# A change to a kernel

A Trainium2 kernel in raw Bass. Each change is traced through the code before it is run; then its result is given, and at the end why.

## The inputs

From the reference program:

~~~python
kernel_name = 'mk_seq_preln_d1_jaxref_r8_e61fa3'
~~~

The reference program's inputs, by name, type and shape:

~~~text
L0_attn_chunk: float32 [16, 512, 128]
L0_attn_Wq: float32 [128, 128]
L0_attn_bq: float32 [128]
L0_attn_Wk: float32 [128, 128]
L0_attn_bk: float32 [128]
L0_attn_Wv: float32 [128, 128]
L0_attn_bv: float32 [128]
L0_attn_Wo: float32 [128, 128]
L0_attn_bo: float32 [128]
L0_ffn_gate_w: float32 [8, 128]
L0_ffn_gate_b: float32 [8]
L0_ffn_w1: float32 [8, 256, 128]
L0_ffn_b1: float32 [8, 256]
L0_ffn_w3: float32 [8, 256, 128]
L0_ffn_b3: float32 [8, 256]
L0_ffn_w2: float32 [8, 128, 128]
L0_ffn_b2: float32 [8, 128]
L0_ffn_sw1: float32 [256, 128]
L0_ffn_sb1: float32 [256]
L0_ffn_sw3: float32 [256, 128]
L0_ffn_sb3: float32 [256]
L0_ffn_sw2: float32 [128, 128]
L0_ffn_sb2: float32 [128]
~~~

## The kernel

This version passes the check below. Lines that stand in the diff are not repeated here, as marked.

~~~python
from contextlib import ExitStack
import concourse.bass as bass
from concourse import mybir
F32 = mybir.dt.float32
F32R = mybir.dt.float32r
ACT = mybir.ActivationFunctionType
ALU = mybir.AluOpType
AX_X = mybir.AxisListType.X
P = 128
D = 128
TOK = 512
CH = TOK // P
NR = 8
NE = NR + 1
# ... lines 15 to 20 stand in the diff
def block_kernel(nc, x_in, w_up, w_down, attn_w, cols, rows, gate_w, b2rows, out):
# ... lines 22 to 27 stand in the diff
        def bank(name):
            return ctx.enter_context(nc.psum_tensor(name, [P, TOK], F32))
        def sem(name):
            return ctx.enter_context(nc.semaphore(name))
        up_f32 = sb("up_f32", [P, NE, 4, P])
        down_f32 = sb("down_f32", [P, NE, D])
        up_hi, up_lo = sb("up_hi", [P, NE, 4, P], F32R), sb("up_lo", [P, NE, 4, P], F32R)
        down_hi, down_lo = sb("down_hi", [P, NE, D], F32R), sb("down_lo", [P, NE, D], F32R)
        attn_sb = sb("attn_sb", [P, 4, P])
        wov = sb("wov", [P, D])
        bvo = sb("bvo", [P, D])
        bv_wide = sb("bv_wide", [P, P])
        col = sb("col", [P, N_COL])
# ... lines 41 to 52 stand in the diff
        stats1, mv1 = sb("stats1", [P, CH, 6]), sb("mv1", [P, 6, CH])
        stats2, mv2 = sb("stats2", [P, CH, 6]), sb("mv2", [P, 6, CH])
        var1, rstd1 = sb("var1", [P, CH]), sb("rstd1", [P, CH])
        var2, rstd2 = sb("var2", [P, CH]), sb("rstd2", [P, CH])
        xn = sb("xn", [P, CH, D])
        xnT = sb("xnT", [P, TOK])
        q_exp, q_relu, qf = sb("q_exp", [P, TOK]), sb("q_relu", [P, TOK]), sb("qf", [P, TOK])
        k_exp, k_relu, kf = sb("k_exp", [P, TOK]), sb("k_relu", [P, TOK]), sb("kf", [P, TOK])
        v1 = sb("v1", [P, CH, D + 1])
        a_diag = sb("a_diag", [P, CH, P])
        a_off = sb("a_off", [P, 6, P])
        x_bo = sb("x_bo", [P, CH, D])
        den, rden = sb("den", [P, CH]), sb("rden", [P, CH])
        y_sb = [sb(f"y_sb{i}", [P, CH, D]) for i in range(2)]
        yn = sb("yn", [P, CH, D])
        ynT_hi = [sb(f"ynT_hi{i}", [P, TOK], F32R) for i in range(2)]
        ynT_lo = [sb(f"ynT_lo{i}", [P, TOK], F32R) for i in range(2)]
        r_max, r_lg, r_ex = sb("r_max", [P, CH]), sb("r_lg", [P, CH, NR]), sb("r_ex", [P, CH, NR])
        r_sum, r_inv, r_sc = sb("r_sum", [P, CH]), sb("r_inv", [P, CH]), sb("r_sc", [P, CH, NR])
        r_b, r_m = sb("r_b", [P, CH, NR]), sb("r_m", [P, 2, CH])
# ... lines 73 to 85 stand in the diff
        act_lo = [sb(f"act_lo{i}", [P, TOK], F32R) for i in range(2)]
        ffT = sb("ffT", [P, TOK])
# ... lines 88 to 94 stand in the diff
        x_loaded = [sem("x_loaded0"), sem("x_loaded1")]
        o_stored = [sem("o_stored0"), sem("o_stored1")]
        pool_const, dve_const = sem("pool_const"), sem("dve_const")
        w_hi_done, w_lo_done = sem("w_hi_done"), sem("w_lo_done")
        wov_mm, wov_ready = sem("wov_mm"), sem("wov_ready")
        ln1_step, ln2_step, route_step, den_step = (sem("ln1_step"), sem("ln2_step"),
                                                    sem("route_step"), sem("den_step"))
        rstd1_done, rstd2_done = sem("rstd1_done"), sem("rstd2_done")
        xn_ready, t1_done, xnT_ready = sem("xn_ready"), sem("t1_done"), sem("xnT_ready")
        q_mm, k_mm, v_mm = sem("q_mm"), sem("k_mm"), sem("v_mm")
        q_read, k_read = sem("q_read"), sem("k_read")
        qk_ready, v_ready = sem("qk_ready"), sem("v_ready")
        diag_mm, off_mm, off2_mm = sem("diag_mm"), sem("off_mm"), sem("off2_mm")
        diag_ready, off_ready, off2_ready = sem("diag_ready"), sem("off_ready"), sem("off2_ready")
        xbo_ready, num_mm, y_ready = sem("xbo_ready"), sem("num_mm"), sem("y_ready")
        yn_ready, t2_done = sem("yn_ready"), sem("t2_done")
        ynT_hi_ready, ynT_lo_ready = sem("ynT_hi_ready"), sem("ynT_lo_ready")
        gate_mm, lg_ready, ex_ready = sem("gate_mm"), sem("lg_ready"), sem("ex_ready")
# ... lines 113 to 119 stand in the diff
        OFF = [(0, 1), (0, 2), (0, 3), (2, 3), (1, 2), (1, 3)]
        def walk(eng, body):
            body(-2, -1, 0, False, False, False, True)
            body(-1, -1, 1, False, False, True, True)
            body(0, 0, 0, True, False, True, True)
            with eng.Fori(0, (NB - 4) // 2) as i:
                body(2 * i + 1, i, 1, True, True, True, True)
                body(2 * i + 2, i + 1, 0, True, True, True, True)
            body(NB - 3, (NB - 3) // 2, 1, True, True, True, True)
            body(NB - 2, (NB - 2) // 2, 0, True, True, True, False)
            body(NB - 1, (NB - 1) // 2, 1, True, True, False, False)
            body(NB, NB // 2, 0, False, True, False, False)
        block = ctx.enter_context(nc.Block())
        @block.sync
        def _(sp):
            sp.dma_start(x_sb[0][:], x_b[0]).then_inc(x_loaded[0], 16)
            sp.dma_start(col[:], cols).then_inc(c_loaded, 16)
# ... lines 137 to 148 stand in the diff
                if old:
                    sp.wait_ge(o_ready, n)
                    sp.dma_start(out_b[n - 1], o_sb[1 - par][:]).then_inc(o_stored[1 - par], 16)
            walk(sp, body)
            for i in range(2):
                sp.wait_ge(o_stored[i], 16 * (NB // 2))
        @block.scalar
        def _(act_e):
            def split_hi(e):
                act_e.wait_ge(w_loaded[e], 32)
                act_e.activation(up_hi[:, e], up_f32[:, e], ACT.Copy).then_inc(w_hi_done, 1)
                act_e.activation(down_hi[:, e], down_f32[:, e], ACT.Copy).then_inc(w_hi_done, 1)
            act_e.wait_ge(wov_mm, 1)
            act_e.activation(wov[:], at_bank[1][:, 0:D], ACT.Copy).then_inc(wov_ready, 1)
            act_e.activation(bvo[:], at_bank[1][:, D:2 * D], ACT.Copy).then_inc(wov_ready, 1)
            def body(n, h, par, ff, old, late, early):
                m = n + 1
                for e in range(NE):
                    u, r = 9 * n + e, (par + e) % 2
                    if ff:
# ... lines 169 to 178 stand in the diff
                    if late and e == 2:
                        act_e.wait_ge(off2_mm, m + 1)
                        act_e.activation(a_off[:, 4:6], at_bank[0][:, 0:2 * P].rearrange("p (k t) -> p k t", t=P),
                                         ACT.Copy).then_inc(off2_ready, 1)
                    if old and e == 2:
# ... lines 184 to 190 stand in the diff
                        act_e.wait_ge(t1_done, m + 2)
                        act_e.activation(xnT[:], at_bank[0][:], ACT.Copy).then_inc(xnT_ready, 1)
                    if ff and e > 0 or old and e == 0:
                        act_e.wait_ge(act_ready, u)
                        if not (isinstance(u, int) and u < 3):
                            act_e.wait_ge(down_done, u - 2)
                        act_e.activation(act_hi[1 - r][:], act[1 - r][:], ACT.Copy).then_inc(act_hi_ready, 1)
                    if ff:
                        act_e.wait_ge(h_ready, 4 * u + 3)
                        act_e.activation(h3_sb[r][1][:], h_bank[2][:], ACT.Identity,
                                         bias=col[:, 4 * e + 2:4 * e + 3]).then_inc(h3_copied, 1)
# ... lines 202 to 214 stand in the diff
                        act_e.wait_ge(k_mm, m + 2)
                        act_e.activation(k_exp[:], at_bank[0][:], ACT.Exp,
                                         bias=col[:, C_BK:C_BK + 1]).then_inc(k_read, 1)
                        act_e.activation(q_relu[:], at_bank[1][:], ACT.Relu,
                                         bias=col[:, C_BQ:C_BQ + 1]).then_inc(q_read, 1)
                        act_e.activation(k_relu[:], at_bank[0][:], ACT.Relu,
                                         bias=col[:, C_BK:C_BK + 1]).then_inc(k_read, 1)
                    if isinstance(n, int) and n == -1:
                        split_hi(e)
            walk(act_e, body)
        @block.vector
        def _(dve):
            def chunk_bc(small):
                return small.unsqueeze(2).to_broadcast([P, CH, NR])
            def norm_stats(src, stats, mv, var, step, m, x_wait=None):
                if x_wait is not None:
                    dve.wait_ge(*x_wait)
                for c in range(CH):
                    i = dve.bn_stats(stats[:, c], src[:, c])
                i.then_inc(step, 1)
                dve.wait_ge(step, LN_STEPS * m + 1)
                dve.tensor_tensor(mv[:, 0], stats[:, :, 1], stats[:, :, 4], ALU.add)
                dve.tensor_tensor(mv[:, 1], stats[:, :, 1], stats[:, :, 4], ALU.subtract)
                dve.tensor_tensor(mv[:, 2], stats[:, :, 2], stats[:, :, 5], ALU.add).then_inc(step, 1)
                dve.wait_ge(step, LN_STEPS * m + 2)
                dve.tensor_scalar(mv[:, 3], mv[:, 0], 0.5, None, ALU.mult)
                dve.scalar_tensor_tensor(mv[:, 4], mv[:, 1], 0.25, mv[:, 1], ALU.mult, ALU.mult).then_inc(step, 1)
                dve.wait_ge(step, LN_STEPS * m + 3)
                dve.tensor_scalar(mv[:, 5], mv[:, 4], LN_EPS, None, ALU.add).then_inc(step, 1)
                dve.wait_ge(step, LN_STEPS * m + 4)
                dve.scalar_tensor_tensor(var[:], mv[:, 2], 1.0 / D, mv[:, 5], ALU.mult, ALU.add).then_inc(step, 1)
            def normalize(dst, src, mv, rstd, ready):
                for c in range(CH):
                    i = dve.tensor_scalar(dst[:, c], src[:, c], mv[:, 3, c:c + 1], rstd[:, c:c + 1],
                                          ALU.subtract, ALU.mult)
                i.then_inc(ready, 1)
# ... lines 251 to 274 stand in the diff
                    link(dve.tensor_tensor(r_w[:, k], r_eq[:, k], rank[:].unsqueeze(1).to_broadcast([P, CH, NR]), ALU.mult))
                    link(dve.reduce_max(r_f[:, k], r_w[:, k], AX_X))
                    link(dve.tensor_tensor(r_oh[:, k], r_w[:, k], chunk_bc(r_f[:, k]), ALU.is_equal))
                if not second:
                    dve.wait_ge(ex_ready, m + 1)
                    link(dve.reduce_sum(r_sum[:], r_ex[:], AX_X))
                    link(dve.reciprocal(r_inv[:], r_sum[:]))
                    link(dve.tensor_tensor(r_sc[:], r_ex[:], chunk_bc(r_inv[:]), ALU.mult))
                    link(dve.tensor_tensor(r_b[:], r_sc[:], row[:, D:D + NR].unsqueeze(1).to_broadcast([P, CH, NR]), ALU.add))
                    best(0, r_b)
                    assert step[0] == 10
                else:
# ... lines 287 to 315 stand in the diff
                            dve.wait_ge(num_mm, 2 * m + g + 1)
                            dve.tensor_scalar(den[:, 2 * g:2 * g + 2], o[:, :, D], DEN_EPS, None, ALU.add).then_inc(den_step, 1)
                            dve.wait_ge(den_step, 4 * m + 2 * g + 1)
                            dve.reciprocal(rden[:, 2 * g:2 * g + 2], den[:, 2 * g:2 * g + 2]).then_inc(den_step, 1)
                            dve.wait_ge(den_step, 4 * m + 2 * g + 2)
                            for c in range(2):
# ... lines 322 to 338 stand in the diff
                        dve.scalar_tensor_tensor(gate_act[r][:], h_bank[1][:], col[:, 4 * e + 1:4 * e + 2],
                                                 h3_sb[r][0][:], ALU.add, ALU.mult).then_inc(h_used, 1)
                    if ff and e > 0 or old and e == 0:
                        dve.wait_ge(lin_ready, u)
                        if e == 1:
                            dve.wait_ge(glu_ready, u)
                            if not (isinstance(u, int) and u < 3):
                                dve.wait_ge(act_lo_ready, u - 2)
                            src = glu
                        else:
                            dve.wait_ge(gluw_ready, NR * n + (e - 1 if e else 0))
                            src = glu_w
                        dve.scalar_tensor_tensor(act[1 - r][:], lin[1 - r][:], 1.0, src[1 - r][:],
                                                 ALU.add, ALU.mult).then_inc(act_ready, 1)
                    if ff:
                        dve.wait_ge(h_used, 2 * u + 1)
                        dve.tensor_scalar(gate_act[r][:], gate_act[r][:], LIMIT, None, ALU.min).then_inc(ga_ready, 1)
                        dve.wait_ge(h3_copied, 2 * u + 2)
# ... lines 357 to 378 stand in the diff
            walk(dve, body)
        @block.gpsimd
        def _(pool):
            def ones_where_zero(t, base, pattern, chan, count):
                pool.wait_ge(pool_const, count)
                pool.affine_select(out=t, in_=t, compare_op=ALU.not_equal, fill=1.0, base=base,
                                   pattern=pattern, channel_multiplier=chan).then_inc(pool_const, 1)
# ... lines 386 to 396 stand in the diff
                               pattern=[[1, P]], channel_multiplier=-1).then_inc(pool_const, 1)
            def rsqrt(var, rstd, step, count, done):
                pool.wait_ge(step, count)
                pool.tensor_tensor(rstd[:], var[:], minus_half[:], ALU.pow).then_inc(done, 1)
            def body(n, h, par, ff, old, late, early):
                m = n + 1
                for e in range(NE):
                    u, r = 9 * n + e, (par + e) % 2
                    if ff and e > 0 or old and e == 0:
                        pool.wait_ge(act_hi_ready, u)
                        pool.tensor_tensor(act_lo[1 - r][:], act[1 - r][:], act_hi[1 - r][:].bitcast(F32),
                                           ALU.subtract).then_inc(act_lo_ready, 1)
                    if late and e == 2:
                        if isinstance(n, int) and n == -1:
                            pool.wait_ge(c_loaded, 64)
                        if not (isinstance(m, int) and m < 1):
                            pool.wait_ge(y_ready, 4 * m)
                        pool.tensor_tensor(x_bo[:], x_sb[1 - par][:], row[:, 0:D].unsqueeze(1).to_broadcast([P, CH, D]),
# ... lines 415 to 425 stand in the diff
                        pool.tensor_tensor(up_lo[:, e], up_f32[:, e], up_hi[:, e].bitcast(F32), ALU.subtract).then_inc(w_lo_done, 1)
                        pool.tensor_tensor(down_lo[:, e], down_f32[:, e], down_hi[:, e].bitcast(F32), ALU.subtract).then_inc(w_lo_done, 1)
            walk(pool, body)
        @block.tensor
        def _(pe):
            def three(out_ap, w_hi, w_lo, x_hi, x_lo, start=True, stop=True):
                pe.matmul(out_ap, w_hi, x_hi, start=start, stop=False)
                pe.matmul(out_ap, w_hi, x_lo, start=False, stop=False)
                return pe.matmul(out_ap, w_lo, x_hi, start=False, stop=stop)
            def transposes(dst, src):
                for c in range(CH):
                    i = pe.transpose(dst[:, c * P:(c + 1) * P], src(c), ident[:])
                return i
            pe.wait_ge(aw_loaded, 16)
            pe.wait_ge(dve_const, 1)
            pe.matmul(at_bank[1][:, 0:D], attn_sb[:, 2], attn_sb[:, 3], start=True, stop=True)
# ... lines 442 to 473 stand in the diff
                m = n + 1
                for e in range(NE):
                    u = 9 * n + e
                    first = isinstance(u, int) and u == 0
                    if ff:
                        if e == 0:
                            pe.wait_ge(ynT_hi_ready, n + 1)
                            pe.wait_ge(ynT_lo_ready, n + 1)
                        if isinstance(n, int) and n == 0:
                            pe.wait_ge(w_lo_done, 2 * e + 2)
                        for k in range(4):
                            if not first:
# ... lines 486 to 514 stand in the diff
                        down(n - 1, 1 - par, NE - 2 + e)
                    if late and e == 0:
                        pe.wait_ge(qk_ready, 2 * m + 2)
# ... lines 518 to 528 stand in the diff
                        i.then_inc(off2_mm, 1)
                    if late and e == 2:
                        pe.wait_ge(off_ready, m + 1)
                        pe.wait_ge(off2_ready, m + 1)
                        for c in range(CH):
                            dst = at_bank[1 - c // 2][:, (c % 2) * (D + 1):(c % 2 + 1) * (D + 1)]
                            for s in range(c + 1):
                                w = a_diag[:, c] if s == c else a_off[:, OFF.index((s, c))]
# ... lines 537 to 547 stand in the diff
                        if late:
# ... lines 549 to 555 stand in the diff
                        if isinstance(n, int) and n == -2:
# ... lines 557 to 563 stand in the diff
                                          start=True, stop=True)
                        i.then_inc(v_mm, 1)
            walk(pe, body)
def kernel(**inputs):
    import numpy as _np
    import concourse.bacc as _bacc
    from concourse import mybir as _mybir
    from concourse.bass_utils import run_bass_kernel_spmd as _run
    a = {k: _np.asarray(v) for k, v in inputs.items()}
    ffn, attn = "L0_ffn_", "L0_attn_"
    x = a[attn + "chunk"]
    def up(name):
        w = _np.concatenate([a[ffn + "s" + name][None], a[ffn + name]])
        return w.reshape(w.shape[0], -1, 2, w.shape[2]).transpose(3, 0, 2, 1)
    def up_bias(name):
        b = _np.concatenate([a[ffn + "s" + name][None], a[ffn + name]])
        return b.reshape(b.shape[0], -1, 2).transpose(1, 0, 2)
    w_up = _np.stack([up("w3"), up("w1")], axis=3).reshape(128, 9, 4, 128)
    b_up = _np.stack([up_bias("b3"), up_bias("b1")], axis=3).reshape(128, 36)
    w_down = _np.concatenate([a[ffn + "sw2"][None], a[ffn + "w2"]]).transpose(2, 0, 1)
    attn_w = _np.stack([a[attn + "Wq"].T, a[attn + "Wk"].T, a[attn + "Wv"], a[attn + "Wo"].T], axis=1)
    cols = _np.concatenate([b_up] + [a[k][:, None] for k in (attn + "bq", attn + "bk", attn + "bv", ffn + "sb2")], axis=1)
    rows = _np.broadcast_to(_np.concatenate([a[attn + "bo"], a[ffn + "gate_b"]])[None], (128, 136))
# ... lines 587 to 593 stand in the diff
    args = [nc.dram_tensor(k, v.shape, _mybir.dt.from_np(v.dtype), kind="ExternalInput").ap()
            for k, v in arrays.items()]
    args.append(nc.dram_tensor("out", arrays["in_x"].shape, _mybir.dt.float32, kind="ExternalOutput").ap())
    block_kernel(nc, *args)
    r = _run(nc, [arrays], core_ids=[0])
    return r.results[0]["out"].reshape(x.shape)
~~~

## The check

Each version is built for the chip and then run in the instruction-level simulator with its race detector on. The run must end, and the outputs must be finite and agree with the reference within bounds. A version can fail by a data race, a semaphore race, a deadlock, NaN or inf, wrong values, a read of memory that it has not written, or a refusal by the build. The simulator fills memory that was never written with NaN and refuses most reads of bytes that still belong to an earlier tile. The race detector takes semaphore waits and drains, with what follows from them, as order. Queue order serves between TensorE's matmuls and transposes, except in the row-tile case below; on another engine it does not order a compute instruction's write after an earlier compute instruction's read, whatever the distance. It also counts as data races, when nothing orders them, two engines on one PSUM bank and 32-partition quadrant, reads included; two matmuls from different row tiles of one tiling mode into one bank and quadrant; and two Pool instructions in which different Q7 cores both read or both write the same 16 partitions, the cores being counted from each operand's start partition. A wait on an engine's compute instruction covers its earlier compute instructions. Most reads of SBUF or PSUM bytes last written under another tensor's name are refused, padding included.

## Change 1, to the kernel above

~~~diff
--- before.py
+++ after.py
@@ -15,6 +15,7 @@
 LIMIT = 7.0
 LN_EPS = 1e-5
 DEN_EPS = 1e-6
+ROUTE_STEPS = 17
 LN_STEPS = 5
 BIG = 1e30
 C_BUP, C_BQ, C_BK, C_BV, C_SB2, N_COL = 0, 4 * NE, 4 * NE + 1, 4 * NE + 2, 4 * NE + 3, 4 * NE + 4
@@ -22,6 +23,7 @@
     NB = x_in.shape[0] // TOK
     x_b = x_in.rearrange("(b c p) d -> b p c d", c=CH, p=P)
     out_b = out.rearrange("(b c p) d -> b p c d", c=CH, p=P)
+    cw_dram = nc.dram_tensor("cw_dram", [2, NR, TOK], F32, kind="Internal").ap()
     with ExitStack() as ctx:
         def sb(name, shape, dt=F32):
             return ctx.enter_context(nc.sbuf_tensor(name, shape, dt))
@@ -41,12 +43,9 @@
         row = sb("row", [P, D + NR])
         gate_f32 = sb("gate_f32", [P, NR])
         gate_hi, gate_lo = sb("gate_hi", [P, NR], F32R), sb("gate_lo", [P, NR], F32R)
-        b2_f32 = sb("b2_f32", [2 * NR, D])
-        b2_hi, b2_lo = sb("b2_hi", [2 * NR, D], F32R), sb("b2_lo", [2 * NR, D], F32R)
+        b2_sb = sb("b2_sb", [NR, D])
         ident = sb("ident", [P, P])
         causal = sb("causal", [P, P])
-        pick_f32 = sb("pick_f32", [2 * NR, NR, P])
-        pick = sb("pick", [2 * NR, NR, P], F32R)
         rank = sb("rank", [P, NR])
         minus_half = sb("minus_half", [P, CH])
         x_sb = [sb(f"x_sb{i}", [P, CH, D]) for i in range(2)]
@@ -73,13 +72,12 @@
         r_eq, r_w = sb("r_eq", [P, 2, CH, NR]), sb("r_w", [P, 2, CH, NR])
         r_f, r_oh = sb("r_f", [P, 2, CH]), sb("r_oh", [P, 2, CH, NR])
         r_b2, r_sel, r_cw = sb("r_b2", [P, CH, NR]), sb("r_sel", [P, CH, NR]), sb("r_cw", [P, CH, NR])
-        cw_parts = sb("cw_parts", [P, CH, 2 * NR], F32R)
-        cwT = [sb(f"cwT{i}", [2 * NR, TOK], F32R) for i in range(2)]
+        cwT = [sb(f"cwT{i}", [NR, TOK]) for i in range(2)]
+        cw_wide = sb("cw_wide", [P, NR, TOK])
         h3_sb = [[sb(f"h3_sb{i}{h}", [P, TOK]) for h in "gl"] for i in range(2)]
         gate_act = [sb(f"gate_act{i}", [P, TOK]) for i in range(2)]
         lin = [sb(f"lin{i}", [P, TOK]) for i in range(2)]
         glu = [sb(f"glu{i}", [P, TOK]) for i in range(2)]
-        cw_wide = [sb(f"cw_wide{i}", [P, TOK]) for i in range(2)]
         glu_w = [sb(f"glu_w{i}", [P, TOK]) for i in range(2)]
         act = [sb(f"act{i}", [P, TOK]) for i in range(2)]
         act_hi = [sb(f"act_hi{i}", [P, TOK], F32R) for i in range(2)]
@@ -88,7 +86,7 @@
         o_sb = [sb(f"o_sb{i}", [P, CH, D]) for i in range(2)]
         h_bank = [bank(f"h_bank{k}") for k in range(4)]
         ff_bank = bank("ff_bank")
-        cw_bank = bank("cw_bank")
+        misc_bank = bank("misc_bank")
         at_bank = [bank(f"at_bank{k}") for k in range(2)]
         w_loaded = [sem(f"w_loaded{e}") for e in range(NE)]
         c_loaded, aw_loaded = sem("c_loaded"), sem("aw_loaded")
@@ -113,7 +111,8 @@
         cw_ready, cwT_mm, cwT_ready = sem("cw_ready"), sem("cwT_mm"), sem("cwT_ready")
         h_ready, h3_copied, h_used = sem("h_ready"), sem("h3_copied"), sem("h_used")
         ga_ready, lin_ready, glu_ready = sem("ga_ready"), sem("lin_ready"), sem("glu_ready")
-        cw_mm, cw_copied, gluw_ready = sem("cw_mm"), sem("cw_copied"), sem("gluw_ready")
+        cw_written, gluw_ready = sem("cw_written"), sem("gluw_ready")
+        cw_loaded = [sem(f"cw_loaded{e}") for e in range(NR)]
         act_ready, act_hi_ready, act_lo_ready = sem("act_ready"), sem("act_hi_ready"), sem("act_lo_ready")
         down_done, ff_copied = sem("down_done"), sem("ff_copied")
         ffo_mm, o_ready = sem("ffo_mm"), sem("o_ready")
@@ -137,12 +136,20 @@
             sp.dma_start(attn_sb[:], attn_w).then_inc(aw_loaded, 16)
             sp.dma_start(row[:], rows).then_inc(c_loaded, 16)
             sp.dma_start(gate_f32[:], gate_w).then_inc(c_loaded, 16)
-            sp.dma_start(b2_f32[:], b2rows).then_inc(c_loaded, 16)
+            sp.dma_start(b2_sb[:], b2rows).then_inc(c_loaded, 16)
             sp.dma_start(x_sb[1][:], x_b[1]).then_inc(x_loaded[1], 16)
             for e in range(NE):
                 sp.dma_start(up_f32[:, e], w_up[:, e]).then_inc(w_loaded[e], 16)
                 sp.dma_start(down_f32[:, e], w_down[:, e]).then_inc(w_loaded[e], 16)
             def body(n, h, par, ff, old, late, early):
+                if ff:
+                    sp.wait_ge(cwT_ready, n + 1)
+                    sp.dma_start(cw_dram[par], cwT[par][:]).then_inc(cw_written, 16)
+                    sp.wait_ge(cw_written, 16 * n + 16)
+                    for e in range(NR):
+                        if not (isinstance(n, int) and n == 0):
+                            sp.wait_ge(gluw_ready, NR * n - NR + e + 1)
+                        sp.dma_start(cw_wide[:, e], cw_dram[par, e:e + 1].broadcast_to([P, TOK])).then_inc(cw_loaded[e], 16)
                 if early and not (isinstance(n, int) and (n < -1 or n + 3 >= NB)):
                     sp.wait_ge(xbo_ready, n + 2)
                     sp.dma_start(x_sb[1 - par][:], x_b[n + 3]).then_inc(x_loaded[1 - par], 16)
@@ -169,10 +176,10 @@
                         act_e.wait_ge(h_ready, 4 * u + 1)
                         act_e.activation(h3_sb[r][0][:], h_bank[0][:], ACT.Identity,
                                          bias=col[:, 4 * e:4 * e + 1]).then_inc(h3_copied, 1)
-                    if ff and e == 1:
+                    if ff and e == 0:
                         act_e.wait_ge(cwT_mm, n + 1)
-                        act_e.activation(cwT[par][:], cw_bank[0:2 * NR, :], ACT.Copy).then_inc(cwT_ready, 1)
-                    if late and e == 2:
+                        act_e.activation(cwT[par][:], misc_bank[0:NR, :], ACT.Copy).then_inc(cwT_ready, 1)
+                    if late and e == 1:
                         act_e.wait_ge(off_mm, m + 1)
                         act_e.activation(a_off[:, 0:4], at_bank[1][:].rearrange("p (k t) -> p k t", t=P),
                                          ACT.Copy).then_inc(off_ready, 1)
@@ -184,7 +191,7 @@
                         act_e.wait_ge(down_done, NE * n)
                         act_e.activation(ffT[:], ff_bank[:], ACT.Identity,
                                          bias=col[:, C_SB2:C_SB2 + 1]).then_inc(ff_copied, 1)
-                    if late and e == 6:
+                    if late and e == 5:
                         act_e.wait_ge(t2_done, m + 1)
                         act_e.activation(ynT_hi[1 - par][:], at_bank[1][:], ACT.Copy).then_inc(ynT_hi_ready, 1)
                     if early and e == 5:
@@ -202,13 +209,10 @@
                         act_e.wait_ge(ga_ready, u + 1)
                         act_e.activation(glu[r][:], gate_act[r][:],
                                          ACT.Gelu_apprx_sigmoid).then_inc(glu_ready, 1)
-                    if ff and e >= 1:
-                        act_e.wait_ge(cw_mm, NR * n + e)
-                        act_e.activation(cw_wide[r][:], cw_bank[:], ACT.Copy).then_inc(cw_copied, 1)
-                    if late and e == 7:
+                    if late and e == 6:
                         act_e.wait_ge(lg_ready, m + 1)
                         act_e.activation(r_ex[:], r_lg[:], ACT.Exp).then_inc(ex_ready, 1)
-                    if early and e == 7:
+                    if early and e == 6:
                         act_e.wait_ge(q_mm, m + 2)
                         act_e.activation(q_exp[:], at_bank[1][:], ACT.Exp,
                                          bias=col[:, C_BQ:C_BQ + 1]).then_inc(q_read, 1)
@@ -251,24 +255,21 @@
             dve.wait_ge(c_loaded, 64)
             dve.tensor_copy(bv_wide[:], col[:, C_BV:C_BV + 1].to_broadcast([P, P])).then_inc(dve_const, 1)
             dve.tensor_copy(gate_hi[:], gate_f32[:]).then_inc(dve_const, 1)
-            dve.tensor_copy(b2_hi[:], b2_f32[:]).then_inc(dve_const, 1)
-            dve.wait_ge(dve_const, 3)
+            dve.wait_ge(dve_const, 2)
             dve.tensor_tensor(gate_lo[:], gate_f32[:], gate_hi[:].bitcast(F32), ALU.subtract).then_inc(dve_const, 1)
-            dve.tensor_tensor(b2_lo[:], b2_f32[:], b2_hi[:].bitcast(F32), ALU.subtract).then_inc(dve_const, 1)
-            dve.wait_ge(pool_const, 9)
-            dve.tensor_copy(pick[:], pick_f32[:]).then_inc(dve_const, 1)
+            dve.wait_ge(pool_const, 7)
             def routing_scores(m):
                 dve.wait_ge(gate_mm, m + 1)
-                lg = cw_bank[:, 0:CH * NR].rearrange("p (c r) -> p c r", r=NR)
+                lg = misc_bank[:, 0:CH * NR].rearrange("p (c r) -> p c r", r=NR)
                 dve.reduce_max(r_max[:], lg, AX_X).then_inc(route_step, 1)
-                dve.wait_ge(route_step, 19 * m + 1)
+                dve.wait_ge(route_step, ROUTE_STEPS * m + 1)
                 dve.tensor_tensor(r_lg[:], lg, chunk_bc(r_max[:]), ALU.subtract).then_inc(lg_ready, 1)
             def routing_choice(m, second):
                 step = [10 if second else 1]
                 def link(ins):
                     step[0] += 1
                     ins.then_inc(route_step, 1)
-                    dve.wait_ge(route_step, 19 * m + step[0])
+                    dve.wait_ge(route_step, ROUTE_STEPS * m + step[0])
                 def best(k, src):
                     link(dve.reduce_max(r_m[:, k], src[:], AX_X))
                     link(dve.tensor_tensor(r_eq[:, k], src[:], chunk_bc(r_m[:, k]), ALU.is_equal))
@@ -287,29 +288,23 @@
                     link(dve.scalar_tensor_tensor(r_b2[:], r_oh[:, 0], -BIG, r_b[:], ALU.mult, ALU.add))
                     best(1, r_b2)
                     link(dve.tensor_tensor(r_sel[:], r_oh[:, 0], r_oh[:, 1], ALU.add))
-                    link(dve.tensor_tensor(r_cw[:], r_sel[:], r_sc[:], ALU.mult))
-                    link(dve.tensor_copy(cw_parts[:, :, 0:NR], r_cw[:]))
-                    assert step[0] == 19
-                    dve.tensor_tensor(cw_parts[:, :, NR:2 * NR], r_cw[:], cw_parts[:, :, 0:NR].bitcast(F32),
-                                      ALU.subtract).then_inc(cw_ready, 1)
+                    assert step[0] == ROUTE_STEPS
+                    dve.tensor_tensor(r_cw[:], r_sel[:], r_sc[:], ALU.mult).then_inc(cw_ready, 1)
             def body(n, h, par, ff, old, late, early):
                 m = n + 1
                 for e in range(NE):
                     u, r = 9 * n + e, (par + e) % 2
-                    if late and e == 0:
-                        dve.wait_ge(q_read, 2 * m + 2)
-                        dve.scalar_tensor_tensor(qf[:], q_exp[:], 1.0, q_relu[:], ALU.min, ALU.add).then_inc(qk_ready, 1)
-                        dve.wait_ge(k_read, 2 * m + 2)
-                        dve.scalar_tensor_tensor(kf[:], k_exp[:], 1.0, k_relu[:], ALU.min, ALU.add).then_inc(qk_ready, 1)
-                    if late and e == 0:
-                        dve.wait_ge(v_mm, m + 1)
-                        dve.tensor_tensor(v1[:, :, 0:D], at_bank[1][:].rearrange("p (c d) -> p c d", d=D),
-                                          bvo[:].unsqueeze(1).to_broadcast([P, CH, D]), ALU.add).then_inc(v_ready, 1)
                     if late and e == 1:
                         dve.wait_ge(diag_mm, m + 1)
                         dve.tensor_tensor(a_diag[:], at_bank[0][:].rearrange("p (c t) -> p c t", t=P),
                                           causal[:].unsqueeze(1).to_broadcast([P, CH, P]), ALU.mult).then_inc(diag_ready, 1)
-                    if late and e == 4:
+                    if old and e == 3:
+                        dve.wait_ge(ffo_mm, n)
+                        if not (isinstance(n, int) and n < 3):
+                            dve.wait_ge(o_stored[1 - par], 16 * (h - (1 if par == 0 else 0)))
+                        dve.tensor_tensor(o_sb[1 - par][:], misc_bank[:].rearrange("p (c d) -> p c d", d=D),
+                                          y_sb[1 - par][:], ALU.add).then_inc(o_ready, 1)
+                    if late and e == 3:
                         dve.wait_ge(xbo_ready, m + 1)
                         for g in range(2):
                             o = at_bank[1 - g][:, 0:2 * (D + 1)].rearrange("p (c d) -> p c d", d=D + 1)
@@ -322,17 +317,28 @@
                                 dve.scalar_tensor_tensor(y_sb[1 - par][:, 2 * g + c], o[:, c, 0:D],
                                                          rden[:, 2 * g + c:2 * g + c + 1], x_bo[:, 2 * g + c],
                                                          ALU.mult, ALU.add).then_inc(y_ready, 1)
-                    if late and e == 5:
+                    if late and e == 4:
                         dve.wait_ge(rstd2_done, m + 1)
                         normalize(yn, y_sb[1 - par], mv2, rstd2, yn_ready)
-                    if early and e == 3:
+                    if early and e == 2:
                         dve.wait_ge(rstd1_done, m + 2)
                         normalize(xn, x_sb[par], mv1, rstd1, xn_ready)
-                    if late and e == 6:
+                    if late and e == 5:
                         dve.wait_ge(t2_done, m + 1)
                         dve.wait_ge(ynT_hi_ready, m + 1)
                         dve.tensor_tensor(ynT_lo[1 - par][:], at_bank[1][:], ynT_hi[1 - par][:].bitcast(F32),
                                           ALU.subtract).then_inc(ynT_lo_ready, 1)
+                    if early and e == 7:
+                        dve.wait_ge(q_read, 2 * m + 4)
+                        dve.scalar_tensor_tensor(qf[:], q_exp[:], 1.0, q_relu[:], ALU.min, ALU.add).then_inc(qk_ready, 1)
+                        dve.wait_ge(k_read, 2 * m + 4)
+                        dve.scalar_tensor_tensor(kf[:], k_exp[:], 1.0, k_relu[:], ALU.min, ALU.add).then_inc(qk_ready, 1)
+                    if late and e == 6:
+                        routing_scores(m)
+                    if early and e == 8:
+                        dve.wait_ge(v_mm, m + 2)
+                        dve.tensor_tensor(v1[:, :, 0:D], at_bank[1][:].rearrange("p (c d) -> p c d", d=D),
+                                          bvo[:].unsqueeze(1).to_broadcast([P, CH, D]), ALU.add).then_inc(v_ready, 1)
                     if ff:
                         dve.wait_ge(h3_copied, 2 * u + 1)
                         dve.wait_ge(h_ready, 4 * u + 2)
@@ -357,22 +363,14 @@
                         dve.wait_ge(h_ready, 4 * u + 4)
                         dve.scalar_tensor_tensor(lin[r][:], h_bank[3][:], col[:, 4 * e + 3:4 * e + 4],
                                                  h3_sb[r][1][:], ALU.add, ALU.mult).then_inc(h_used, 1)
-                    if old and e == 3:
-                        dve.wait_ge(ffo_mm, n)
-                        if not (isinstance(n, int) and n < 3):
-                            dve.wait_ge(o_stored[1 - par], 16 * (h - (1 if par == 0 else 0)))
-                        dve.tensor_tensor(o_sb[1 - par][:], cw_bank[:].rearrange("p (c d) -> p c d", d=D),
-                                          y_sb[1 - par][:], ALU.add).then_inc(o_ready, 1)
+                    if late and e == 3:
+                        norm_stats(y_sb[1 - par], stats2, mv2, var2, ln2_step, m, (y_ready, 4 * m + 4))
+                    if early and e == 1:
+                        norm_stats(x_sb[par], stats1, mv1, var1, ln1_step, m + 1, (x_loaded[par], 16 * (h + 2)))
                     if late and e == 7:
-                        routing_scores(m)
-                    if late and e == 4:
-                        norm_stats(y_sb[1 - par], stats2, mv2, var2, ln2_step, m, (y_ready, 4 * m + 4))
-                    if early and e == 2:
-                        norm_stats(x_sb[par], stats1, mv1, var1, ln1_step, m + 1, (x_loaded[par], 16 * (h + 2)))
+                        routing_choice(m, False)
                     if late and e == 8:
-                        routing_choice(m, False)
-                    if ff and e == 0:
-                        routing_choice(n, True)
+                        routing_choice(m, True)
                     if ff:
                         dve.wait_ge(h_used, 2 * u + 2)
                         dve.tensor_scalar(lin[r][:], lin[r][:], LIMIT, -LIMIT, ALU.min, ALU.max).then_inc(lin_ready, 1)
@@ -386,11 +384,8 @@
             pool.memset(minus_half[:], -0.5).then_inc(pool_const, 1)
             pool.memset(ident[:], 0.0).then_inc(pool_const, 1)
             pool.memset(causal[:], 1.0).then_inc(pool_const, 1)
-            pool.memset(pick_f32[:], 0.0).then_inc(pool_const, 1)
             pool.memset(v1[:], 1.0).then_inc(pool_const, 1)
             ones_where_zero(ident[:], 0, [[-1, P]], 1, 2)
-            ones_where_zero(pick_f32[:], 0, [[-1, NR], [0, P]], 1, 4)
-            ones_where_zero(pick_f32[:], -NR, [[-1, NR], [0, P]], 1, 7)
             pool.iota(rank[:], pattern=[[-1, NR]], base=NR, channel_multiplier=0,
                       allow_small_or_imprecise_dtypes=True).then_inc(pool_const, 1)
             pool.affine_select(out=causal[:], in_=causal[:], compare_op=ALU.is_ge, fill=0.0, base=0,
@@ -415,11 +410,11 @@
                                            ALU.add).then_inc(xbo_ready, 1)
                     if ff and e >= 1:
                         pool.wait_ge(glu_ready, u + 1)
-                        pool.wait_ge(cw_copied, NR * n + e)
-                        pool.tensor_tensor(glu_w[r][:], glu[r][:], cw_wide[r][:], ALU.mult).then_inc(gluw_ready, 1)
-                    if late and e == 4:
+                        pool.wait_ge(cw_loaded[e - 1], 16 * n + 16)
+                        pool.tensor_tensor(glu_w[r][:], glu[r][:], cw_wide[:, e - 1], ALU.mult).then_inc(gluw_ready, 1)
+                    if late and e == 3:
                         rsqrt(var2, rstd2, ln2_step, LN_STEPS * (m + 1), rstd2_done)
-                    if early and e == 2:
+                    if early and e == 1:
                         rsqrt(var1, rstd1, ln1_step, LN_STEPS * (m + 2), rstd1_done)
                     if isinstance(n, int) and n == -1:
                         pool.wait_ge(w_hi_done, 2 * e + 2)
@@ -442,32 +437,29 @@
             pe.matmul(at_bank[1][:, D:2 * D], bv_wide[:], attn_sb[:, 3], start=True, stop=True).then_inc(wov_mm, 1)
             def scores(dst, s, t):
                 return pe.matmul(dst, kf[:, s * P:(s + 1) * P], qf[:, t * P:(t + 1) * P], start=True, stop=True)
-            pe.wait_ge(pool_const, 6)
+            pe.wait_ge(pool_const, 5)
             def down(n, par, e):
                 pe.wait_ge(act_lo_ready, 9 * n + e + 1)
                 if e == 0:
                     if not (isinstance(n, int) and n == 0):
                         pe.wait_ge(ff_copied, n)
                     pe.wait_ge(cwT_ready, n + 1)
-                    pe.matmul(ff_bank[:], b2_hi[:], cwT[par][:], start=True, stop=False)
-                    pe.matmul(ff_bank[:], b2_lo[:], cwT[par][:], start=False, stop=False)
+                    pe.matmul(ff_bank[:], b2_sb[:], cwT[par][:], start=True, stop=False)
                 r = (par + e) % 2
                 three(ff_bank[:], down_hi[:, e], down_lo[:, e], act_hi[r][:], act_lo[r][:],
                       start=False, stop=(e == NE - 1)).then_inc(down_done, 1)
             def batch_rows(n):
                 pe.wait_ge(ff_copied, n)
-                if not (isinstance(n, int) and n == NB):
-                    pe.wait_ge(cw_copied, NR * n + 2)
-                transposes(cw_bank, lambda c: ffT[:, c * P:(c + 1) * P]).then_inc(ffo_mm, 1)
+                transposes(misc_bank, lambda c: ffT[:, c * P:(c + 1) * P]).then_inc(ffo_mm, 1)
             def logits(n, par):
                 pe.wait_ge(ynT_lo_ready, n + 2)
                 if isinstance(n, int) and n == -1:
-                    pe.wait_ge(dve_const, 6)
-                else:
-                    pe.wait_ge(cw_copied, NR * n + 6)
+                    pe.wait_ge(dve_const, 3)
+                elif not (isinstance(n, int) and n == 0):
+                    pe.wait_ge(o_ready, n)
                 for c in range(CH):
                     t = slice(c * P, (c + 1) * P)
-                    i = three(cw_bank[:, c * NR:(c + 1) * NR], ynT_hi[1 - par][:, t], ynT_lo[1 - par][:, t],
+                    i = three(misc_bank[:, c * NR:(c + 1) * NR], ynT_hi[1 - par][:, t], ynT_lo[1 - par][:, t],
                               gate_hi[:], gate_lo[:])
                 i.then_inc(gate_mm, 1)
             def body(n, h, par, ff, old, late, early):
@@ -486,29 +478,6 @@
                                 pe.wait_ge(h_used if k % 2 else h3_copied, 2 * u - 1 + k // 2)
                             three(h_bank[k][:], up_hi[:, e, k], up_lo[:, e, k], ynT_hi[par][:],
                                   ynT_lo[par][:]).then_inc(h_ready, 1)
-                            if k == 1 and e == 1:
-                                pe.wait_ge(cw_ready, n + 1)
-                                if not (isinstance(n, int) and n == 0):
-                                    pe.wait_ge(cw_copied, NR * n)
-                                for c in range(CH):
-                                    i = pe.transpose(cw_bank[0:2 * NR, c * P:(c + 1) * P],
-                                                     cw_parts[:, c].bitcast(F32), ident[:])
-                                i.then_inc(cwT_mm, 1)
-                            if k == 1 and old and e == 3:
-                                batch_rows(n)
-                            if k == 1 and late and e == 7:
-                                logits(n, par)
-                        if e >= 1:
-                            if e == 1:
-                                pe.wait_ge(cwT_ready, n + 1)
-                            else:
-                                pe.wait_ge(cw_copied, NR * n + e - 1)
-                            if old and e == 3:
-                                pe.wait_ge(o_ready, n)
-                            if late and e == 7:
-                                pe.wait_ge(lg_ready, m + 1)
-                            pe.matmul(cw_bank[:], pick[:, e - 1], cwT[par][:], start=True,
-                                      stop=True).then_inc(cw_mm, 1)
                     if ff and e >= 2:
                         down(n, par, e - 2)
                     if old and e < 2:
@@ -518,11 +487,11 @@
                         for c in range(CH):
                             i = scores(at_bank[0][:, c * P:(c + 1) * P], c, c)
                         i.then_inc(diag_mm, 1)
-                    if late and e == 1:
                         pe.wait_ge(v_ready, m + 1)
                         for k in range(4):
                             i = scores(at_bank[1][:, k * P:(k + 1) * P], *OFF[k])
                         i.then_inc(off_mm, 1)
+                    if late and e == 1:
                         pe.wait_ge(diag_ready, m + 1)
                         for k in range(2):
                             i = scores(at_bank[0][:, k * P:(k + 1) * P], *OFF[4 + k])
@@ -537,11 +506,16 @@
                                 i = pe.matmul(dst, w, v1[:, s], start=(s == 0), stop=(s == c))
                             if c % 2:
                                 i.then_inc(num_mm, 1)
-                    if not ff and old and e == 3:
+                    if old and e == 2:
                         batch_rows(n)
-                    if not ff and late and e == 7:
+                    if late and e == 5:
                         logits(n, par)
-                    if late and e == 5:
+                    if late and e == 8:
+                        pe.wait_ge(cw_ready, n + 2)
+                        for c in range(CH):
+                            i = pe.transpose(misc_bank[0:NR, c * P:(c + 1) * P], r_cw[:, c], ident[:])
+                        i.then_inc(cwT_mm, 1)
+                    if late and e == 4:
                         pe.wait_ge(yn_ready, m + 1)
                         transposes(at_bank[1], lambda c: yn[:, c]).then_inc(t2_done, 1)
                     if early and e == 4:
@@ -549,7 +523,7 @@
                             pe.wait_ge(y_ready, 4 * m + 4)
                         pe.wait_ge(xn_ready, m + 2)
                         transposes(at_bank[0], lambda c: xn[:, c]).then_inc(t1_done, 1)
-                    if early and e == 6:
+                    if early and e == 5:
                         pe.wait_ge(xnT_ready, m + 2)
                         if late:
                             pe.wait_ge(ynT_lo_ready, m + 1)
@@ -557,7 +531,7 @@
                             pe.wait_ge(wov_ready, 2)
                         pe.matmul(at_bank[1][:], attn_sb[:, 0], xnT[:], start=True, stop=True).then_inc(q_mm, 1)
                         pe.matmul(at_bank[0][:], attn_sb[:, 1], xnT[:], start=True, stop=True).then_inc(k_mm, 1)
-                    if early and e == 8:
+                    if early and e == 7:
                         pe.wait_ge(q_read, 2 * m + 4)
                         for c in range(CH):
                             i = pe.matmul(at_bank[1][:, c * D:(c + 1) * D], xnT[:, c * P:(c + 1) * P], wov[:],
@@ -587,7 +561,7 @@
     arrays = {
         "in_x": x.reshape(-1, x.shape[-1]), "in_w_up": w_up, "in_w_down": w_down, "in_attn_w": attn_w,
         "in_cols": cols, "in_rows": rows, "in_gate_w": a[ffn + "gate_w"].T,
-        "in_b2rows": _np.concatenate([a[ffn + "b2"], a[ffn + "b2"]]),
+        "in_b2rows": a[ffn + "b2"],
     }
     arrays = {k: _np.ascontiguousarray(v) for k, v in arrays.items()}
     nc = _bacc.Bacc("TRN2", target_bir_lowering=False, num_devices=1)
~~~

### Trace

1. Hunks in order.
- `ROUTE_STEPS = 17` replaces the literal 19; a DRAM tensor `cw_dram` [2,8,512] is added.
- `b2_sb` [8,128] replaces the hi/lo pairs; `pick` is removed.
- `cwT` becomes fp32 [8,512]; `cw_wide` becomes [P,8,512]; `cw_bank` is renamed `misc_bank`.
- `cw_mm` and `cw_copied` go; `cw_written` and `cw_loaded[0..7]` come.
- SP stores `cwT` to DRAM and loads eight broadcasts.
- ACT, DVE, Pool and PE move attention, norm, logits and routing one or more `e` earlier. `qf`, `kf` and `v1` are now made at the end of the preceding body.
- Three Pool constant instructions and their waits go; `dve_const` and `pool_const` counts change.

2. Constants.
- `dve_const`: `bv_wide` 1, `gate_hi` 2, `gate_lo` 3. DVE waits 2 before `gate_lo`, and PE waits 3 in `logits(-1)`.
- `c_loaded`: col, row, gate and b2 make 64, which DVE waits for. PE's `dve_const` wait therefore also covers `b2_sb`.
- `pool_const`: four memsets give 1 to 4 (`v1` is 4), the ident select 5, iota 6, the causal select 7. PE waits 5 for `ident`; DVE waits 7, all of them.

3. The removed Pool block held `ones_where_zero(pick_f32[:], -NR, ..., 7)`, whose wait on 7 also covered the `causal` memset. Does the causal `affine_select` now lack order after `pool.memset(causal[:], 1.0)`? The remaining wait is on 2, while that memset increments to 3. The v1 memset, the ident select and iota lie between. Both causal instructions cover the same 128 partitions from partition 0. The Trainium skill's GPSIMD page says core k serves its own 16 partitions and starts instruction N+1 when it finishes its share of N; the stale read it warns of is of a different core's partitions. So each core reads its own earlier write, three instructions back. The stated no-order rule is for a write after an earlier read; this is a read and write after a write. No printed line waits on 3, so some risk stays with the detector.

4. Routing count. First half: max 1, sum 2, inv 3, sc 4, b 5, `best` 6 to 10. Second half starts at 10: b2 11, `best` 12 to 16, sel 17. Seventeen increments per batch match `ROUTE_STEPS * m`, and both asserts hold. `r_cw` increments `cw_ready`, m+1 in total; PE waits `n + 2`, the same number.

5. `r_cw` and `r_sc` reuse on DVE. The read of `r_sc` by `r_cw` in body n-1 precedes the write of `r_sc` in body n at e=7. Between them DVE waits on `gluw_ready` of batch n, which follows `cw_loaded`, `cwT_ready`, `cwT_mm` and `cw_ready`. That chain also orders PE's transpose read of `r_cw` before its rewrite. At n=0 it begins with `gluw_ready` 1 at e=2.

6. The DRAM path. For n=0, SP waits `cwT_ready` 1, stores, waits `cw_written` 16, and loads e=0..7. For n=1 it waits `gluw_ready` 1..8 before overwriting each `cw_wide[:, e]`. Rewriting `cw_dram[par]` at n=2 follows body 1's waits for `gluw_ready` up to 8, so batch 0's loads have landed. The DMA page of the Trainium skill requires the full completion wait before a dependent DMA; `16 * n + 16` is that, with one DMA in flight on the semaphore. Each `cw_loaded[e]` likewise has one load outstanding. For `cwT[par]`, ACT's rewrite waits `cwT_mm`, which follows PE's older matmul and, through DVE and Pool, the older store.

7. `misc_bank` over a middle body n. ACT reads `cwT` at e=0. PE's `batch_rows` at e=2 waits `ff_copied` n, an ACT instruction later than that read. DVE adds at e=3, giving `o_ready` n; `logits` at e=5 waits for it. DVE reads the logits twice at e=6; the transpose at e=8 waits `cw_ready`, later on DVE. At n=0 `logits` has no `o_ready` wait, but `down(0)` at e=2 already waited `cwT_ready` 1. At n=NB, `ff_copied` NB depends on DVE's last acts, which follow the previous o read. No open collision.

8. `y_sb[1 - par]`: at e=3 DVE reads batch n-1 into `o_sb`, then writes batch n+1 there. Is this write after a read ordered? Before the write stands `dve.wait_ge(den_step, 4 * m + 2 * g + 1)`, on a DVE instruction issued after the o add. A wait on it covers the earlier read.

9. `at_bank` moves. v at e=7 goes to bank 1 after `q_read` 2m+4. DVE makes `v1` at e=8; the next body's off scores wait `v_ready`. Diag writes bank 0 after `qk_ready`, which followed `k_read` 2m+4. `qf` and `v1` rewrites at e=7 and 8 follow DVE's `num_mm` waits at e=3, hence all PE reads. The t2 transpose at e=4 waits `yn_ready`; q at e=5 waits `ynT_lo_ready`. In body -2 the numbers are `q_read` 2 and `v_mm` 1, correct.

10. Deadlock. PE e=5 logits need DVE e=5 `ynT_lo`, which needs PE e=4 and ACT e=5. DVE e=6 scores need PE e=5, whose `down` needs act 3, made at DVE e=4. ACT e=6 exp follows DVE e=6. DVE e=7 needs ACT e=6; PE e=8 transposes need DVE e=8, which needs only PE's earlier up matmuls. SP body n needs ACT e=0, while `gluw` is first needed by DVE at e=2. Norm 2: DVE e=3, Pool e=3, DVE e=4. No cycle.

11. Operands. `b2_sb` and `cwT` are both fp32 with K=8, N=512, one bank; `start=True` then fp32r matmuls accumulate. The transposes write 8 partitions from 0. SBUF grows about 3 KiB; `cw_wide` is written by DMA before Pool reads it.

12. Forecast: counts, bank reuse and the queue cycle all close. The riskiest changed access is the causal `affine_select`, whose covering wait left with `pick`; it closes only by each Q7 core working in order on its own partitions. A race report there is the alternative; a pass is more likely.

Verdict before the run: it passes the check (chance of passing: 66 in 100).

### Result

The version failed with a data race.

~~~text
RaceCondition: Single-core race (core 0)
READ(causal) without proper synchronization with prior op WRITE(causal) which is Pool instruction #7, but this READ is only synchronized with Pool instructions through #6.
Prior Instruction I-2919 :  PL Memset out=[dt.float32@causal_set:[[128, 128], [1, 128]]] mode=Const constant=1065353216  update:S[pool_const]++1
Current Instruction I-2926 :  PL TensorScalarAffineSelect out=[dt.float32@causal_set:[[128, 128], [1, 128]]] in=[R[Pool_zero], dt.float32@causal_set:[[128, 128], [1, 128]]] base=0 pattern=[[1, 128]] channel_multiplier=-1 compare_op=AluOpType.is_ge fill_value=nan  update:S[pool_const]++1
~~~

## Trying a fix

Step 3 of the trace found this access and left the risk open. Pool #7, I-2919, is the `causal` memset, count 3; the remaining wait on 2 orders only through #6. I-2926, the select, needs a Pool wait or an explicit drain before it that covers the memset. A wait on 6, just before it, counts all six earlier increments.

~~~diff
--- before.py
+++ after.py
@@ -389,4 +389,5 @@
             pool.iota(rank[:], pattern=[[-1, NR]], base=NR, channel_multiplier=0,
                       allow_small_or_imprecise_dtypes=True).then_inc(pool_const, 1)
+            pool.wait_ge(pool_const, 6)
             pool.affine_select(out=causal[:], in_=causal[:], compare_op=ALU.is_ge, fill=0.0, base=0,
                                pattern=[[1, P]], channel_multiplier=-1).then_inc(pool_const, 1)
~~~

Four memsets, the `ident` select and iota reach 6 before the `causal` select, so the wait can be met and covers the memset. No increment is added: PE's wait on 5 and DVE's wait on 7 keep their meaning. The remaining risk is a second fault hidden by this early stop, in the DRAM path or the moved bank accesses. Their chains close when recounted, so a pass is likely. Chance of passing: 84 in 100.

The patched version passed the check.

The run confirms that the added wait closes the report and that no second fault lay behind it in the check; the patched version was not run on a chip. The wait on 6 cures the fault with more order than needed: 3 reaches the `causal` memset, while 6 also holds the select for the `v1` memset, the `ident` select and iota. The change stays whole, and the printed code shows no other place to mend.

## Why change 1 failed

The rule comes from the check: waits and drains make order, and among compute instructions queue order serves only between TensorE's matmuls and transposes, except in the row-tile case. A Pool instruction that reads what an earlier one wrote therefore needs a wait or drain that, directly or through other waits, reaches the writer.

Before the change, `ones_where_zero(pick_f32[:], -NR, [[-1, NR], [0, P]], 1, 7)` stood in between, and its `pool.wait_ge(pool_const, count)` covered the first seven increments, the `causal` memset among them.

Whether a chip would be harmed is unclear and not run. Both instructions use all 128 partitions from the same start, so each Q7 core would read what it wrote itself. The Trainium skill's GPSIMD page measures stale reads across different cores. The added wait may therefore do no more on a chip than give the order that the check asks for.

The trace in hindsight. Step 3 had the right place and the right pair, then played the suspicion down with the rule that core k serves its own partitions, taken from a warning about different cores, and with "The stated no-order rule is for a write after an earlier read". Among compute instructions the check excepts only TensorE's queue from needing waits or drains. The code showed this too: each `ones_where_zero` waits for its own tile's memset, and `dve.wait_ge(dve_const, 2)` guards a read after a write on one engine.

Step 12 repeated the argument as "it closes only by each Q7 core working in order".

Step 10's "which needs only PE's earlier up matmuls" is too narrow: by e=8 DVE has also waited for `v_mm`, `ex_ready` and ACT and Pool results. The conclusion of no cycle stands, as the patched version ended its run.

Two slips did not decide the outcome. Step 3's "three instructions back" is one short: three Pool instructions lie between, so the memset is the fourth before the select. Step 7's "ACT reads `cwT` at e=0" should say that ACT reads `misc_bank` and writes `cwT`.

To carry over. When a change deletes instructions with waits, list every earlier instruction that those waits covered. Check that each later access that conflicts with one of them, on the same engine too, is still ordered after it by a wait or drain, directly or through others. Among compute instructions, only between TensorE's matmuls and transposes does queue order serve instead, except for two matmuls from different row tiles of one tiling mode into one bank and quadrant.
